# A change to a kernel

A Trainium2 kernel in raw Bass. Each change is traced through the code before it is run; then its result is given, and at the end why.

## The inputs

From the reference program:

~~~python
kernel_name = 'mk_decoder_postln_d1_seqx_r4_68b6b9'
~~~

The reference program's inputs, by name, type and shape:

~~~text
x: float32 [16, 112, 256]
ctx_1024: float32 [16, 375, 256]
L0_attn_ln0_w: float32 [256]
L0_attn_ln0_b: float32 [256]
L0_attn_ln1_w: float32 [4, 256]
L0_attn_ln1_b: float32 [4, 256]
L0_attn_ln2_w: float32 [4, 256]
L0_attn_ln2_b: float32 [4, 256]
L0_attn_time_decay: float32 [4, 256]
L0_attn_time_first: float32 [4, 256]
L0_attn_tmk: float32 [4, 256]
L0_attn_tmv: float32 [4, 256]
L0_attn_tmr: float32 [4, 256]
L0_attn_Wk: float32 [4, 256, 256]
L0_attn_Wv: float32 [4, 256, 256]
L0_attn_Wr: float32 [4, 256, 256]
L0_attn_Wo: float32 [4, 256, 256]
L0_attn_cmk: float32 [4, 256]
L0_attn_cmr: float32 [4, 256]
L0_attn_Wck: float32 [4, 1024, 256]
L0_attn_Wcv: float32 [4, 256, 1024]
L0_attn_Wcr: float32 [4, 256, 256]
L0_xattn_Wq: float32 [256, 256]
L0_xattn_bq: float32 [256]
L0_xattn_Wk: float32 [256, 256]
L0_xattn_bk: float32 [256]
L0_xattn_Wv: float32 [256, 256]
L0_xattn_bv: float32 [256]
L0_xattn_Wp: float32 [256, 256]
L0_xattn_bp: float32 [256]
L0_ffn_w_router: float32 [256, 8]
L0_ffn_w_gating: float32 [256, 8]
L0_ffn_w_gate: float32 [8, 256, 1024]
L0_ffn_w_up: float32 [8, 256, 1024]
L0_ffn_w_down: float32 [8, 1024, 256]
~~~

## The kernel

This version passes the check below. Parts that the changes do not touch are left out, as marked.

~~~python
from contextlib import ExitStack
import concourse.bass as bass
from concourse import mybir
from concourse.alu_op_type import AluOpType as ALU
FP32 = mybir.dt.float32
F32R = mybir.dt.float32r
ACT = mybir.ActivationFunctionType
AX = mybir.AxisListType
P = 128
B, T, C = 16, 112, 256
L, F = 4, 1024
CB = C // P
G = 4
GROUPS = B // G
STEPS = L * GROUPS
T1 = T + 1
# ... lines 17 to 20 left out
LN_EXP, EXP_TANH = "natural_log_exp_and_others", "exp_and_others"
FT = F // P
NAMES = ["ln1w", "ln1b", "tmk", "tmv", "tmr", "td", "u", "ln2w", "ln2b", "cmk", "cmr", "w", "pmk", "pmr"]
PRM = {n: i for i, n in enumerate(NAMES)}
NPRM, NPRM_IN = len(NAMES), NAMES.index("w")
S = 375
# ... lines 27 to 34 left out
N = B * T
TILES = N // P
# ... lines 37 to 52 left out
def load_half(engine, raw, io, e, h, loaded):
    f = slice(h * FB * P, (h + 1) * FB * P)
    for j, name in enumerate(("w_gate", "w_up")):
        w = io[name].rearrange("e (b p) f -> p e b f", p=P)
        engine.dma_start(raw[:, j * CB * FB * P:(j + 1) * CB * FB * P].rearrange("p (b f) -> p b f", b=CB),
                         w[:, e, :, f]).then_inc(loaded, 16)
    w = io["w_down"].rearrange("e (f p) c -> p e f c", p=P)
    engine.dma_start(raw[:, 2 * CB * FB * P:WH].rearrange("p (f c) -> p f c", f=FB),
                     w[:, e, h * FB:(h + 1) * FB, :]).then_inc(loaded, 16)
def load_context(engine, io, ct, ct_in, j):
    engine.dma_start(ct[j % 2], io["ctx_t"][:, :, j * CG * S:(j + 1) * CG * S]).then_inc(ct_in[j % 2], 16)
def rwkv_phase(nc, g, io, ctx):
    tiles = ExitStack()
    with tiles:
        def sb(name, shape, dt=FP32):
            return tiles.enter_context(nc.sbuf_tensor(name, shape, dt))
        def sem(name):
            return ctx.enter_context(nc.semaphore(name))
# ... lines 71 to 73 left out
        wckh, wckl = sb("wckh", [P, CB * F], F32R), sb("wckl", [P, CB * F], F32R)
        wcvh, wcvl = sb("wcvh", [P, FT * C], F32R), sb("wcvl", [P, FT * C], F32R)
        wcr = sb("wcr", [P, CB, C])
        prm = sb("prm", [P, L, CB, NPRM])
        eps, most = sb("eps", [P, 1]), sb("most", [P, 1])
        st = {k: sb(f"st{k}", [T, G // 2, 6]) for k in (0, 1, 2)}
        moments = {k: st[k][:].rearrange("p i (e n) -> p (i e) n", n=3) for k in (0, 1, 2)}
        mean = {k: moments[k][:, :, 1] for k in (0, 1, 2)}
        m2 = {k: moments[k][:, :, 2] for k in (0, 1, 2)}
        lnv = {k: sb(f"lnv{k}", [T, G]) for k in (0, 1, 2)}
# ... lines 84 to 90 stand in the diff
        ckh = sb("ckh", [P, CB, G * T], F32R)
        with nc.sbuf_tensor("mix_ck", [P, CB, G, T], FP32) as t:
            mixed["ck"] = t
        ckl = sb("ckl", [P, CB, G * T], F32R)
        with nc.sbuf_tensor("kf", [P, FT, G * T], FP32) as t:
            kf = [t[:, 2 * j:2 * j + 2] for j in range(FT // 2)]
# ... lines 97 to 101 left out
        ln0w, ln0b = sb("ln0w", [T, C]), sb("ln0b", [T, C])
        xn[1], h[1] = sb("xn1", [T, G, C]), sb("h1", [P, CB, G, T1])
        mixed.update({n: sb("mix_" + n, [P, CB, G, T]) for n in ("k", "v", "r")})
        kp = sb("kp", [P, CB, G, T1])
        v = sb("v", [P, CB, G, T])
        th = sb("th", [P, CB, G, T])
        pp = sb("pp", [P, CB, G, T1])
        reset = sb("reset", [P, G, T1])
        decay = sb("decay", [P, CB, G, T1])
# ... lines 111 to 114 left out
        e1b, e2b = sb("e1b", [P, CB, G, T1]), sb("e2b", [P, CB, G, T1])
        lnden, rec = e2b[:, :, :, 1:T1], e1b[:, :, :, 1:T1]
        aa = sb("aa", [P, CB, G, T1])
        bb = sb("bb", [P, CB, G, T1])
        pair = [tiles.enter_context(nc.psum_tensor(f"pair{i}", [P, 2, 512], FP32)) for i in range(4)]
        params_in = sem("params_in")
        x_in = [sem(f"x_in{c}") for c in range(GROUPS)]
        wexp_done, w_ready = sem("wexp_done"), sem("w_ready")
        w_in = {n: sem("w_in_" + n) for n in ("k", "v", "r", "o", "cr")}
        stage_in, whi_ready, wlo_ready = ({w: sem(f"{n}_{w}") for w in ("ck", "cv")}
                                          for n in ("stage_in", "whi_ready", "wlo_ready"))
        const_set = sem("const_set")
# ... lines 127 to 136 stand in the diff
        arg_ready, side_ready, exp_ready = sem("arg_ready"), sem("side_ready"), sem("exp_ready")
        den_ready, num_ready, denlog, rec_ready = sem("den_ready"), sem("num_ready"), sem("denlog"), sem("rec_ready")
        wkv_ready = sem("wkv_ready")
        wo_done = sem("wo_done")
        ck_done, relu_done, square_done = sem("ck_done"), sem("relu_done"), sem("square_done")
        kfh_ready, kfl_ready = sem("kfh_ready"), sem("kfl_ready")
        cr_done, cth_ready = sem("cr_done"), sem("cth_ready")
        cv_done, cq_done, x_done = sem("cv_done"), sem("cq_done"), sem("x_done")
        dve_step = sem("dve_step")
        KVR = (1, 2, 0)
        HIDDEN = (1, 0, 2, 1)
        def valid(m):
            return 0 <= m < STEPS
        g["wo_done"], g["x_done"] = wo_done, x_done
        def gpsimd(pool):
            for t in (h[1], h[2], e1b, e2b, aa):
                pool.memset(t[:, :, :, 0:1], 0.0).then_inc(const_set, 1)
            pool.memset(kp[:, :, :, 0:1], NEVER).then_inc(const_set, 1)
            pool.memset(eps[:], EPS).then_inc(const_set, 1)
            pool.memset(most[:], MOST).then_inc(const_set, 1)
            pool.memset(reset[:], 0.0).then_inc(const_set, 1)
            pool.memset(ident[:], 0.0).then_inc(const_set, 1)
            pool.wait_ge(const_set, 10)
            pool.memset(reset[:, :, 0:1], 2 * NEVER).then_inc(const_set, 1)
            pool.affine_select(out=ident[:], in_=ident[:], compare_op=ALU.not_equal, fill=1.0, base=0,
# ... lines 162 to 173 stand in the diff
                if l:
                    sp.wait_ge(whi_ready[name], l)
# ... lines 176 to 191 stand in the diff
            sp.dma_start(g["wkv"][:], io["wkv"]).then_inc(g["wkv_in"], 16)
            load_context(sp, io, g["ct"], g["ct_in"], 0)
        def vector(dve):
            attention_begins, attention = g["attention"]["vector"](dve)
            steps = [0]
            def did(ins):
# ... lines 198 to 200 left out
            def after(n):
                dve.wait_ge(dve_step, n)
            def chunk(m):
                c = m % GROUPS
                return x[:, c * G:(c + 1) * G, :]
            def param(m, b, name):
                return prm[:, m // GROUPS, b, PRM[name]:PRM[name] + 1]
            def stats(k, xc):
                for i in range(G // 2):
                    dve.bn_stats(st[k][:, i, :], xc[:, 2 * i:2 * i + 2, :].rearrange("p g c -> p c g"))\
                        .then_inc(lnstat[k], 1)
            def rsqrt(k, m):
                dve.wait_ge(lny0[k], m + 1)
                after(did(dve.tensor_tensor(yy[k][:], y0[k][:], y0[k][:], ALU.mult)))
                after(did(dve.scalar_tensor_tensor(yy[k][:], m2[k], C * EPS, yy[k][:], ALU.add, ALU.mult)))
                after(did(dve.scalar_tensor_tensor(rstd[k][:], yy[k][:], -3.0 * C, y0[k][:], ALU.add, ALU.mult)))
            def normalise(k, xc):
                for i in range(G):
                    n = did(dve.tensor_scalar(xc[:, i, :], xc[:, i, :], mean[k][:, i:i + 1], rstd[k][:, i:i + 1],
                                              ALU.subtract, ALU.mult))
                return n
# ... lines 222 to 238 stand in the diff
                    after(sums[m - 1])
                dve.wait_ge(h_ready[1], CB * (m + 1))
                return did(dve.tensor_tensor(tokens(diff), at(h[1], 1), at(h[1], 0), ALU.subtract))
            def mix1(m):
                after(difference(m))
                for name, mu in zip(("k", "v", "r"), ("tmk", "tmv", "tmr")):
                    for b in range(CB):
                        dve.scalar_tensor_tensor(mixed[name][:, b], diff[:, b], param(m, b, mu),
                                                 h[1][:, b, :, 0:T], ALU.mult, ALU.add).then_inc(mix1_ready, 1)
            def mix2(m, i, name, mu):
                for b in range(CB):
                    dve.wait_ge(past_ready, 2 * CB * m + CB * i + b + 1)
                    dve.scalar_tensor_tensor(mixed[name][:, b], h[2][:, b, :, 1:T1], param(m, b, mu),
# ... lines 252 to 258 left out
            def wkv_arguments(m):
                n = 0
                if m % GROUPS == 0:
                    for b in range(CB):
                        n = did(dve.tensor_scalar(decay[:, b], reset[:], param(m, b, "w"), None, ALU.add))
                    after(n)
                dve.wait_ge(k_out, m + 1)
                n = did(dve.tensor_tensor_scan(flat(pp), flat(decay), flat(kp), 0.0, ALU.add, ALU.max))
                du = rw[m % 2]
                after(n)
                dve.tensor_tensor(tokens(dp), at(pp, 0), at(pp, 1), ALU.subtract).then_inc(arg_ready, 1)
                dve.tensor_tensor(tokens(dk), at(kp, 1), at(pp, 1), ALU.subtract).then_inc(arg_ready, 1)
                for b in range(CB):
                    dve.scalar_tensor_tensor(du[:, b], kp[:, b, :, 1:T1], param(m, b, "u"),
                                             pp[:, b, :, 0:T], ALU.add, ALU.subtract).then_inc(arg_ready, 1)
            def wkv_sums(m):
                dve.wait_ge(exp_ready, 4 * m + 3)
                did(dve.tensor_tensor_scan(flat(bb), flat(e1b), flat(e2b), 0.0, ALU.mult, ALU.add))
                dve.wait_ge(v_out, m + 1)
                n = did(dve.tensor_tensor(at(aa, 1), at(e2b, 1), tokens(v), ALU.mult))
                after(n)
                did(dve.tensor_tensor_scan(flat(aa), flat(e1b), flat(aa), 0.0, ALU.mult, ALU.add))
            def wkv_denominator(m):
                dve.wait_ge(exp_ready, 4 * m + 4)
                dve.tensor_tensor(tokens(dp), tokens(eu), at(bb, 0), ALU.add).then_inc(den_ready, 1)
            sums = {}
            def wkv_numerator(m):
                du = rw[m % 2]
                after(did(dve.tensor_tensor(tokens(dk), tokens(eu), tokens(v), ALU.mult)))
                sums[m] = did(dve.tensor_tensor(tokens(du), tokens(dk), at(aa, 0), ALU.add))
            def wkv_gated(m):
                du = rw[m % 2]
                dve.wait_ge(th_ready, m + 1)
                after(sums[m])
                dve.scalar_tensor_tensor(du[:], th[:], 1.0, du[:], ALU.add, ALU.mult).then_inc(num_ready, 1)
            def wkv_out(m):
                dve.wait_ge(rec_ready, m + 1)
                dve.wait_ge(mix1_ready, 6 * min(m + 2, STEPS))
                if m:
                    dve.wait_ge(mix2_ready, 4 * m)
                after(did(dve.tensor_tensor(tokens(dk), tokens(dp), at(e1b, 1), ALU.mult)))
                n = did(dve.scalar_tensor_tensor(tokens(dk), tokens(dk), 2.0, at(e1b, 1), ALU.subtract, ALU.mult))
                dve.wait_ge(num_ready, m + 1)
                after(n)
                dve.scalar_tensor_tensor(tokens(rw[m % 2]), tokens(rw[m % 2]), -0.5, tokens(dk), ALU.mult, ALU.mult)\
                    .then_inc(wkv_ready, 1)
            def add_wkv(m):
                xc = chunk(m)
                dve.wait_ge(wo_done, m + 1)
                return did(dve.tensor_tensor(xc.rearrange("p (i g) c -> p i (g c)", i=2),
                                             xc.rearrange("p (i g) c -> p i (g c)", i=2), pair[0][0:T], ALU.add))
            def low_ck(m):
                dve.wait_ge(ckh_ready, m + 1)
                dve.tensor_tensor(ckl[:], mixed["ck"][:].rearrange("p b g t -> p b (g t)"), ckh[:], ALU.subtract)\
# ... lines 313 to 317 left out
            def low_weights(l, name, tile, high, used, per):
                dve.wait_ge(whi_ready[name], l + 1)
                if l:
                    dve.wait_ge(used, per * GROUPS * l)
                dve.tensor_tensor(tile[:], stage[name], high[:], ALU.subtract).then_inc(wlo_ready[name], 1)
            def gate_channel(m):
                for i in range(2):
# ... lines 325 to 328 left out
                    dve.scalar_tensor_tensor(cth[:, g2], cth[:, g2], 1.0,
                                             pair[3][0:T, i].rearrange("p (g c) -> p g c", c=C),
                                             ALU.add, ALU.mult).then_inc(cq_done, 1)
            def add_channel(m):
                xc = chunk(m)
                for i in range(2):
                    g2 = slice(2 * i, 2 * i + 2)
                    dve.wait_ge(cq_done, 2 * m + i + 1)
                    dve.scalar_tensor_tensor(xc[:, g2], cth[:, g2], 0.5, xc[:, g2], ALU.mult, ALU.add)\
# ... lines 338 to 341 left out
            dve.tensor_scalar(prm[:, :, :, pw:pw + 1], prm[:, :, :, pw:pw + 1], -1.0, None, ALU.mult).then_inc(w_ready, 1)
            for name in ("ln1w", "ln2w"):
                p = PRM[name]
                dve.tensor_scalar(prm[:, :, :, p:p + 1], prm[:, :, :, p:p + 1], UNIT, None, ALU.mult).then_inc(w_ready, 1)
            for name, mu in (("pmk", "cmk"), ("pmr", "cmr")):
                p, c = PRM[name], PRM[mu]
# ... lines 348 to 355 stand in the diff
                if valid(s + 1):
                    wkv_denominator(s + 1)
                    wkv_numerator(s + 1)
                if valid(s):
                    rsqrt(2, s)
                    set_shift(2)
                if valid(s - 1):
                    low_kf(s - 1, 3)
                if valid(s + 2):
                    mix1(s + 2)
                if valid(s + 1):
                    wkv_gated(s + 1)
                if valid(s):
                    mix2(s, 0, "cr", "cmr")
                if s == STEPS - 1:
                    mix2(s, 1, "ck", "cmk")
                if valid(s - 1):
                    gate_channel(s - 1)
                if valid(s) and s < STEPS - 1:
                    mix2(s, 1, "ck", "cmk")
                if valid(s - 1):
                    add_channel(s - 1)
                if valid(s):
# ... lines 379 to 392 stand in the diff
                    wkv_arguments(s + 2)
                if valid(s):
                    if s % GROUPS == 0:
                        low_weights(s // GROUPS, "cv", wcvl, wcvh, cv_done, 2)
                    low_kf(s, 0)
                if valid(s + 3):
                    rsqrt(1, s + 3)
                    set_shift(1)
                if valid(s + 2):
                    wkv_sums(s + 2)
# ... lines 403 to 406 left out
        def scalar(act):
            context_first, attention = g["attention"]["scalar"](act)
            def param(m, b, name):
                return prm[:, m // GROUPS, b, PRM[name]:PRM[name] + 1]
            def padded(t):
                return t.rearrange("p (g t) -> p g t", t=T)
            def rsqrt0(k, m):
                act.wait_ge(lnstat[k], G // 2 * (m + 1))
                act.activation(lnv[k][:], m2[k], ACT.Ln, bias=eps[0:T, :], scale=1.0 / C).then_inc(lnlog[k], 1)
                act.wait_ge(lnlog[k], m + 1)
                act.activation(y0[k][:], lnv[k][:], ACT.Exp, scale=-0.5).then_inc(lny0[k], 1)
            def norm_out(k, m, banks, w, b_):
                for b in range(CB):
                    act.wait_ge(turned[k], CB * m + b + 1)
                    act.activation(h[k][:, b, :, 1:T1], padded(banks[:, b, 0:G * T]), ACT.Identity,
                                   bias=param(m, b, b_), scale=param(m, b, w)).then_inc(h_ready[k], 1)
            def past(m, i, name, mu):
                act.wait_ge(h_ready[2], CB * (m + 1))
                if m:
                    act.wait_ge(*((cr_done, m) if name == "cr" else (ck_done, 4 * m)))
                for b in range(CB):
                    act.activation(mixed[name][:, b], h[2][:, b, :, 0:T], ACT.Copy, scale=param(m, b, mu))\
                        .then_inc(past_ready, 1)
# ... lines 430 to 437 stand in the diff
                act.wait_ge(kvr_done, 3 * m + which + 1)
                act.activation(dst, pair[KVR[which]][:, :, 0:G * T].rearrange("p b (g t) -> p b g t", t=T), func,
                               scale=scale).then_inc(done, 1)
            def high_ck(m):
                act.wait_ge(mix2_ready, 4 * m + 4)
                act.activation(ckh[:], mixed["ck"][:].rearrange("p b g t -> p b (g t)"), ACT.Copy).then_inc(ckh_ready, 1)
            def hidden(m, j):
                act.wait_ge(ck_done, 4 * m + j + 1)
# ... lines 446 to 448 left out
                act.activation(t, pair[HIDDEN[j]][:, :, 0:G * T], ACT.Relu).then_inc(relu_done, 1)
# ... lines 450 to 453 left out
            def high_weights(l, name, tile, used, per):
                act.wait_ge(stage_in[name], 16 * (l + 1))
                if l:
                    act.wait_ge(used, per * GROUPS * l)
                act.activation(tile[:], stage[name], ACT.Copy).then_inc(whi_ready[name], 1)
            def wkv_exp(m, what):
                act.wait_ge(arg_ready, 4 * m + (what + 1 if what < 2 else 4))
                if what == 0:
                    for b in range(CB):
                        act.activation(e1b[:, b, :, 1:T1], dp[:, b], ACT.Exp, bias=param(m, b, "w"))\
                            .then_inc(exp_ready, 1)
                elif what == 1:
                    act.activation(e2b[:, :, :, 1:T1], dk[:], ACT.Exp).then_inc(exp_ready, 1)
                else:
                    act.activation(eu[:], rw[m % 2][:], ACT.Relu, bias=most[:], scale=-1.0).then_inc(side_ready, 1)
                    act.wait_ge(side_ready, m + 1)
                    act.activation(eu[:], eu[:], ACT.Exp, bias=most[:], scale=-1.0).then_inc(exp_ready, 1)
            def reciprocal0(m):
                act.wait_ge(den_ready, m + 1)
                act.activation(lnden, dp[:], ACT.Ln).then_inc(denlog, 1)
                act.wait_ge(denlog, m + 1)
                act.activation(rec, lnden, ACT.Exp, scale=-1.0).then_inc(rec_ready, 1)
            def gate(m):
# ... lines 477 to 479 left out
                act.activation(cth[:], pair[3][0:T].rearrange("p i (g c) -> p (i g) c", c=C), ACT.Tanh,
                               scale=0.5).then_inc(cth_ready, 1)
            act.wait_ge(const_set, 12)
            act.wait_ge(params_in, 48)
            act.preload_act_table_set(LN_EXP)
            act.activation(prm[:, :, :, PRM["w"]:PRM["w"] + 1], prm[:, :, :, PRM["td"]:PRM["td"] + 1],
# ... lines 486 to 492 stand in the diff
                    norm_out(1, s + 2, pair[2], "ln1w", "ln1b")
                if valid(s):
                    normalise(2, s)
                if valid(s + 1):
                    reciprocal0(s + 1)
# ... lines 498 to 512 stand in the diff
                        context_first()
                if valid(s + 2):
                    if s + 2:
                        act.wait_ge(num_ready, s + 2)
                    out(s + 2, 1, v[:], v_out)
                if valid(s + 2) or valid(s):
                    act.preload_act_table_set(EXP_TANH)
                if valid(s + 2):
                    out(s + 2, 2, th[:], th_ready, ACT.Tanh, 0.5)
                if valid(s):
                    if s % GROUPS == 0:
                        high_weights(s // GROUPS, "cv", wcvh, cv_done, 2)
# ... lines 525 to 531 stand in the diff
                if valid(s + 2):
                    wkv_exp(s + 2, 0)
                    wkv_exp(s + 2, 1)
                if valid(s):
                    hidden(s, 1)
                if valid(s):
                    hidden(s, 2)
                if valid(s + 3):
                    normalise(1, s + 3)
                if valid(s + 2):
                    wkv_exp(s + 2, 2)
# ... lines 543 to 545 left out
        def tensor(pe):
            pe.wait_ge(const_set, 12)
            def turn(k, m, banks):
                pe.wait_ge(xn_ready[k], m + 1)
                for b in range(CB):
                    for i in range(G):
                        ins = pe.transpose(banks[:, b, i * T:(i + 1) * T], xn[k][:, i, b * P:(b + 1) * P],
                                           ident[0:T, 0:T])
                    ins.then_inc(turned[k], 1)
            def project(m, which, w, src, name):
                pe.wait_ge(w_in[name], 16 * (m // GROUPS + 1))
                for o in range(CB):
                    for b in range(CB):
                        if o == 0:
                            pe.wait_ge(mix1_ready, 6 * m + CB * which + b + 1)
                        ins = pe.matmul(pair[KVR[which]][:, o, 0:G * T], w[:, b, o * P:(o + 1) * P],
# ... lines 562 to 571 left out
            def hidden(m, j):
                banks = pair[HIDDEN[j]]
                for i in range(2):
                    n = 0
                    o = (2 * j + i) * P
                    for w, a in ((wckh, ckh), (wckl, ckh), (wckh, ckl)):
# ... lines 578 to 583 left out
                ins.then_inc(ck_done, 1)
            def channel_out(m, pairs):
                for p in pairs:
                    pe.wait_ge(kfl_ready, FT // 2 * m + p + 1)
                    for i in range(G):
                        for f in range(2):
                            j = 2 * p + f
                            for n, (a, w) in enumerate(((kfh[:, j], wcvh), (kfh[:, j], wcvl), (kfl[p][:, f], wcvh))):
                                ins = pe.matmul(pair[3][0:T, i // 2, (i % 2) * C:(i % 2 + 1) * C],
# ... lines 593 to 597 left out
            for s in range(-3, STEPS + 1):
                m = s
                if valid(m):
# ... lines 601 to 603 left out
                    else:
                        pe.wait_ge(th_ready, 2)
                    tokens_out(pair[0], rw[m % 2], wo, wkv_ready, m, 1).then_inc(wo_done, 1)
# ... lines 607 to 612 left out
                if valid(m):
                    if m and s < 1:
                        pe.wait_ge(v_out, m)
                    turn(1, m, pair[2])
                if s == STEPS - 1:
                    turn(2, s, pair[0])
# ... lines 619 to 622 left out
                if valid(m) and s < STEPS - 1:
                    turn(2, m, pair[0])
                m = s + 2
                if valid(m):
                    if m == 1:
                        pe.wait_ge(k_out, 1)
# ... lines 629 to 632 left out
                    elif m:
                        pe.wait_ge(th_ready, 1)
                    project(m, 2, wr, mixed["r"], "r")
                m = s
                if valid(m):
# ... lines 638 to 640 left out
                    tokens_out(pair[3], mixed["cr"], wcr, mix2_ready, 4 * m, CB).then_inc(cr_done, 1)
                    pe.wait_ge(wlo_ready["ck"], m // GROUPS + 1)
                    pe.wait_ge(ckh_ready, m + 1)
                    if valid(m + 2):
                        pe.wait_ge(k_out, m + 3)
                    hidden(m, 0)
                    if valid(m + 2):
                        pe.wait_ge(th_ready, m + 3)
                    hidden(m, 1)
                    if valid(m + 2):
                        pe.wait_ge(v_out, m + 3)
# ... lines 652 to 655 left out
def attention_phase(nc, g, io, ctx):
    tiles = ExitStack()
    with tiles:
        def sb(name, shape, dt=FP32):
            return tiles.enter_context(nc.sbuf_tensor(name, shape, dt))
        def sem(name):
            return ctx.enter_context(nc.semaphore(name))
# ... lines 663 to 669 left out
        rowh, rowl, bias = (sb(n, [P, 3, C], F32R) for n in ("rowh", "rowl", "bias"))
# ... lines 671 to 685 left out
        lnv, y0, yy, rstd, shift = ({i: sb(f"{n}{i}", [T, G]) for i in (1, 2)}
# ... lines 687 to 709 left out
        lnstat, lnlog, lny0, shift_ready = ({i: sem(f"{n}{i}") for i in (1, 2)}
# ... lines 711 to 716 left out
        dve_step = sem("adve_step")
# ... lines 718 to 721 left out
        def gpsimd(pool):
            pool.wait_ge(g["wo_done"], STEPS)
# ... lines 724 to 738 left out
        def sync(sp):
            xv = io["x"].rearrange("b t c -> t b c")
            def load_x(c):
                sp.dma_start(xin[c % 2][:], xv[:, c * G:(c + 1) * G, :]).then_inc(xin_in[c % 2], 16)
            sp.wait_ge(g["wo_done"], STEPS)
            sp.wait_ge(rows_set, 2)
            for j, name in enumerate(("bk", "bq", "bp")):
                sp.dma_start(rows[0:2, j, :], io[name].partition_broadcast(2)).then_inc(rows_in, 16)
            sp.dma_start(bv[:], io["bv"]).then_inc(bv_in, 16)
            for tile, name in ((wq, "wq"), (wp, "wp")):
                sp.dma_start(tile[:], io[name]).then_inc(w_in, 16)
            load_context(sp, io, ct, ct_in, 1)
            sp.wait_ge(g["x_done"], 2 * STEPS)
            load_x(0)
            load_x(1)
            sp.dma_start(g["wrt"][:], io["wrt"]).then_inc(g["wrt_in"], 16)
            load_half(sp, g["raw"][0], io, 0, 0, g["raw_in"][0])
            for j in range(2, B // CG):
                sp.wait_ge(ctl_ready, CG * (j - 1))
                load_context(sp, io, ct, ct_in, j)
                if j * CG % G == 0 and j * CG // G >= 2:
                    c = j * CG // G
                    sp.wait_ge(sum_done, c - 1)
                    load_x(c)
            for c in range(GROUPS):
                sp.wait_ge(x2_ready, c + 1)
                sp.dma_start(io["x2"].rearrange("(s t) c -> t s c", t=T)[:, c * G:(c + 1) * G, :],
                             x[:, c * G:(c + 1) * G, :]).then_inc(g["x2_kept"], 16)
        def vector(dve):
# ... lines 768 to 772 left out
            def after(n):
                dve.wait_ge(dve_step, n)
            def chunk(c):
                return x[:, c * G:(c + 1) * G, :]
# ... lines 777 to 784 left out
            def split_rows(j, n):
# ... lines 786 to 790 left out
                dve.scalar_tensor_tensor(bias[:, r], rowl[:, r], ident[:, 1:2], rowm[:, r], ALU.mult, ALU.add)\
# ... lines 792 to 829 left out
            def stats(i, c):
                xc = chunk(c)
                for j in range(G // 2):
                    dve.bn_stats(st[i][:, j, :], xc[:, 2 * j:2 * j + 2, :].rearrange("p g c -> p c g"))\
                        .then_inc(lnstat[i], 1)
            def rsqrt(i, c):
                dve.wait_ge(lny0[i], c + 1)
                after(did(dve.tensor_tensor(yy[i][:], y0[i][:], y0[i][:], ALU.mult)))
                after(did(dve.scalar_tensor_tensor(yy[i][:], m2[i], C * EPS, yy[i][:], ALU.add, ALU.mult)))
                after(did(dve.tensor_scalar(yy[i][:], yy[i][:], UNIT, 1.5, ALU.mult, ALU.add)))
                after(did(dve.tensor_tensor(rstd[i][:], yy[i][:], y0[i][:], ALU.mult)))
                dve.scalar_tensor_tensor(shift[i][:], mean[i], -1.0, rstd[i][:], ALU.mult, ALU.mult)\
                    .then_inc(shift_ready[i], 1)
            def add_input(c):
                dve.wait_ge(xin_in[c % 2], 16 * (c // 2 + 1))
                dve.tensor_tensor(chunk(c), chunk(c), xin[c % 2][:], ALU.add).then_inc(sum_done, 1)
                dve.wait_ge(sum_done, c + 1)
                stats(1, c)
# ... lines 848 to 869 left out
            def add_attention(c):
                dve.wait_ge(pj_done, c + 1)
                dve.tensor_tensor(chunk(c), chunk(c), tiles(abanks), ALU.add).then_inc(x2_added, 1)
                dve.wait_ge(x2_added, c + 1)
                stats(2, c)
# ... lines 875 to 880 left out
            def low_weights(j):
                dve.wait_ge(g["wh_ready"], j + 1)
                dve.tensor_tensor(part(g["wl"][0], j), part(g["raw"][0], j), part(g["wh"][0], j), ALU.subtract)\
                    .then_inc(g["wl_ready"], 1)
# ... lines 885 to 893 left out
            def groups():
                dve.wait_ge(mask_set, 3)
                for n in range(SLOTS):
# ... lines 897 to 913 left out
                    if i == 0 and c1 is not None:
                        rsqrt(1, c1)
# ... lines 916 to 921 left out
                    if i == 3 and c2 is not None:
                        rsqrt(2, c2)
                    if B < n < B + GROUPS:
                        split_x2(n - B - 1)
                        low_weights(n - B - 1)
            return begin, groups
        def scalar(act):
            def v_out(s):
# ... lines 930 to 936 left out
            def rsqrt0(i, c):
                act.wait_ge(lnstat[i], G // 2 * (c + 1))
                act.activation(lnv[i][:], m2[i], ACT.Ln, bias=eps[0:T, :], scale=1.0 / C).then_inc(lnlog[i], 1)
                act.wait_ge(lnlog[i], c + 1)
                act.activation(y0[i][:], lnv[i][:], ACT.Exp, scale=-0.5).then_inc(lny0[i], 1)
            def normalise(i, c, done):
                act.wait_ge(shift_ready[i], c + 1)
                for j in range(c * G, (c + 1) * G):
                    ins = act.activation(x[:, j, :], x[:, j, :], ACT.Identity, bias=shift[i][:, j % G:j % G + 1],
                                         scale=rstd[i][:, j % G:j % G + 1])
                ins.then_inc(done, 1)
# ... lines 948 to 951 left out
            def high_weights(j):
                if j == 0:
                    act.wait_ge(g["raw_in"][0], 48)
                act.activation(part(g["wh"][0], j), part(g["raw"][0], j), ACT.Copy).then_inc(g["wh_ready"], 1)
# ... lines 956 to 963 left out
            def begin():
                act.wait_ge(g["wo_done"], STEPS)
# ... lines 966 to 969 left out
            def groups():
                act.wait_ge(const_set, 4)
                v_out(0)
                for n in range(SLOTS):
# ... lines 974 to 979 left out
                    if i == 0 and c1 is not None:
                        rsqrt0(1, c1)
                    if i == 3 and c2 is not None:
                        rsqrt0(2, c2)
# ... lines 984 to 986 left out
                    if n + 1 < B:
                        v_out(n + 1)
# ... lines 989 to 994 left out
                    if i == 0 and c1 is not None:
                        normalise(1, c1, x1_ready)
                        act.wait_ge(x1_turned, CB * (c1 + 1))
                        act.activation(xt[:], qbanks[:, :, 0:G * T], ACT.Copy).then_inc(xt_ready, 1)
                    if i == 3 and c2 is not None:
                        normalise(2, c2, x2_ready)
                    if B <= n < B + GROUPS - 1:
                        x2_out(n - B)
                        high_weights(n - B)
# ... lines 1004 to 1006 left out
        def tensor(pe):
            def add_bias(out, j, tokens):
                return pe.matmul(out, onesr[:, 0:tokens], bias[:, j, :], start=False, stop=True)
# ... lines 1010 to 1120 left out
def expert_phase(nc, g, io):
    ctx = ExitStack()
    with ctx:
        def sb(name, shape, dt=FP32):
            return ctx.enter_context(nc.sbuf_tensor(name, shape, dt))
        def sem(name):
            return ctx.enter_context(nc.semaphore(name))
# ... lines 1128 to 1142 left out
        lnv, y0, yy, rstd, shift = (sb(n, [P, TILES]) for n in ("flnv", "fy0", "fyy", "frstd", "fshift"))
# ... lines 1144 to 1153 left out
        lnstat, lnlog, lny0, shift_ready, out_ready, out_stored = (sem(n) for n in (
            "flnstat", "flnlog", "flny0", "fshift_ready", "out_ready", "out_stored"))
        dve_step = sem("fdve_step")
# ... lines 1157 to 1184 left out
        def _(sp):
            load_half(sp, raw[1], io, 0, 1, raw_in[1])
            with sp.Fori(1, E) as e:
                for h in range(2):
                    sp.wait_ge(wh_ready, SPLIT_E * e - SPLIT_E + 3 * h + 3)
                    sp.wait_ge(wl_ready, SPLIT_E * e - SPLIT_E + 3 * h + 3)
                    load_half(sp, raw[h], io, e, h, raw_in[h])
            sp.wait_ge(x2_kept, 16 * GROUPS)
            sp.dma_start(xk[:], io["x2"].rearrange("(k p) c -> p k c", p=P)).then_inc(xk_in, 16)
            for c in range(GROUPS):
                k = slice(tiles(c).start, tiles(c).stop)
                sp.wait_ge(out_ready, c + 1)
                sp.dma_start(io["out"].rearrange("b t c -> (b t) c").rearrange("(k p) c -> p k c", p=P)[:, k, :],
# ... lines 1198 to 1200 left out
        def _(dve):
# ... lines 1202 to 1206 left out
            def after(n):
                dve.wait_ge(dve_step, n)
# ... lines 1209 to 1213 left out
            def low_weights(e, h, j):
                reached(dve, wh_ready, e * SPLIT_E + 3 * h + j + 1)
                reached(dve, down_done, e * DOWN_E + downs(h * GROUPS - GROUPS))
                dve.tensor_tensor(part(wl[h], j), part(raw[h], j), part(wh[h], j), ALU.subtract).then_inc(wl_ready, 1)
# ... lines 1218 to 1264 left out
            def expert(e):
                for t in range(STEPS_E):
                    for f in range(FB):
# ... lines 1268 to 1271 left out
                        if f == 1 and t % GROUPS and not (isinstance(e, int) and e == E - 1 and t > GROUPS):
                            e_, h_ = following(e, t // GROUPS)
                            low_weights(e_, h_, t % GROUPS - 1)
# ... lines 1275 to 1278 left out
            def final_stats(c):
                k = tiles(c)
                xc = xk[:, k.start:k.stop, :]
                dve.wait_ge(xk_in, 16)
                dve.wait_ge(acc_done, (E - 1) * ACC_E + accs(STEPS_E - GROUPS + c) + len(k))
                after(did(dve.tensor_tensor(xc, xc, acc[:, k.start:k.stop, :], ALU.add)))
# ... lines 1285 to 1292 left out
            def final_scale(c):
# ... lines 1294 to 1299 left out
                dve.scalar_tensor_tensor(shift[:, k], mv[:, k, 0], -1.0, rstd[:, k], ALU.mult, ALU.mult)\
                    .then_inc(shift_ready, 1)
# ... lines 1302 to 1315 left out
        def _(act):
            def high_weights(e, h, j):
                if j == 0:
                    act.wait_ge(raw_in[h], 48 * e + 48)
                reached(act, down_done, e * DOWN_E + downs(h * GROUPS - GROUPS))
                act.activation(part(wh[h], j), part(raw[h], j), ACT.Copy).then_inc(wh_ready, 1)
# ... lines 1322 to 1328 left out
            def expert(e):
                for t in range(STEPS_E):
                    w = columns(t % GROUPS).stop - columns(t % GROUPS).start
                    for f in range(FB):
# ... lines 1333 to 1338 left out
                        if f == 1 and t % GROUPS and not (isinstance(e, int) and e == E - 1 and t > GROUPS):
                            e_, h_ = following(e, t // GROUPS)
                            high_weights(e_, h_, t % GROUPS - 1)
            act.preload_act_table_set(LN_EXP)
# ... lines 1343 to 1352 left out
            act.preload_act_table_set(LN_EXP)
            def rsqrt0(c):
                k = slice(tiles(c).start, tiles(c).stop)
                act.wait_ge(lnstat, c + 1)
                act.activation(lnv[:, k], mv[:, k, 1], ACT.Ln, bias=eps[:]).then_inc(lnlog, 1)
                act.wait_ge(lnlog, c + 1)
                act.activation(y0[:, k], lnv[:, k], ACT.Exp, scale=-0.5).then_inc(lny0, 1)
            def final_norm(c):
                act.wait_ge(shift_ready, c + 1)
                for k in tiles(c):
                    ins = act.activation(acc[:, k, :], xk[:, k, :], ACT.Identity, bias=shift[:, k:k + 1],
                                         scale=rstd[:, k:k + 1])
                ins.then_inc(out_ready, 1)
            rsqrt0(0)
            rsqrt0(1)
            for c in range(GROUPS):
                final_norm(c)
                if c + 2 < GROUPS:
                    rsqrt0(c + 2)
# ... lines 1372 to 1421 left out
def build(nc, io):
    with ExitStack() as ctx:
        g = {
            "x": ctx.enter_context(nc.sbuf_tensor("x", [T, B, C], FP32)),
            "ident": ctx.enter_context(nc.sbuf_tensor("ident", [P, P], FP32)),
            "raw": [ctx.enter_context(nc.sbuf_tensor(f"raw{i}", [P, WH], FP32)) for i in range(2)],
            "ct_in": [ctx.enter_context(nc.semaphore(f"ct_in{i}")) for i in range(2)],
            "wkv_in": ctx.enter_context(nc.semaphore("wkv_in")),
            "raw_in": [ctx.enter_context(nc.semaphore(f"raw_in{i}")) for i in range(2)],
            "x2_kept": ctx.enter_context(nc.semaphore("x2_kept")),
# ... lines 1432 to 1434 left out
        g["stage"] = {"ck": g["raw"][0][:, 0:CB * F], "cv": g["raw"][1][:, 0:CB * F]}
# ... lines 1436 to 1439 left out
        rwkv = rwkv_phase(nc, g, io, phases)
# ... lines 1441 to 1446 left out
        attention = g["attention"] = attention_phase(nc, g, io, phases)
# ... lines 1448 to 1467 left out
        expert_phase(nc, g, io)
def lay_out(inputs):
# ... lines 1470 to 1474 left out
    out = {"x": a["x"], "ln0_w": a["attn_ln0_w"], "ln0_b": a["attn_ln0_b"]}
    for n, name in (("k", "Wk"), ("v", "Wv"), ("r", "Wr"), ("o", "Wo"), ("ck", "Wck"), ("cr", "Wcr"), ("cv", "Wcv")):
        out["w_" + n] = rows(np.swapaxes(a["attn_" + name], -1, -2))
    prm = [a["attn_" + n] for n in ("ln1_w", "ln1_b", "tmk", "tmv", "tmr", "time_decay", "time_first", "ln2_w",
# ... lines 1479 to 1490 left out
def kernel(**inputs):
# ... lines 1492 to 1495 left out
    io = {n: nc.dram_tensor(f"in_{n}", a.shape, mybir.dt.from_np(a.dtype), kind="ExternalInput").ap()
          for n, a in arrays.items()}
    io["x2"] = nc.dram_tensor("x2_kept", (N, C), FP32, kind="Internal").ap()
    io["out"] = nc.dram_tensor("out_x", (B, T, C), FP32, kind="ExternalOutput").ap()
# ... lines 1500 to 1502 left out
~~~

## The check

Each version is built for the chip and then run in the instruction-level simulator with its race detector on. The run must end, and the outputs must be finite and agree with the reference within bounds. A version can fail by a data race, a semaphore race, a deadlock, NaN or inf, wrong values, a read of memory that it has not written, or a refusal by the build. The simulator fills memory that was never written with NaN and refuses most reads of bytes that still belong to an earlier tile.

## Change 1, to the kernel above

~~~diff
--- before.py
+++ after.py
@@ -84,7 +84,7 @@
         y0 = {k: sb(f"y0{k}", [T, G]) for k in (0, 1, 2)}
         yy = {k: sb(f"yy{k}", [T, G]) for k in (0, 1, 2)}
         rstd = {k: sb(f"rstd{k}", [T, G]) for k in (0, 1, 2)}
-        shift = {k: sb(f"shift{k}", [T, G]) for k in (1, 2)}
+        shift = {k: sb(f"shift{k}", [T, G]) for k in (0, 1, 2)}
         xn, h, mixed = {}, {}, {}
         xn[2], h[2] = sb("xn2", [T, G, C]), sb("h2", [P, CB, G, T1])
         mixed["cr"] = sb("mix_cr", [P, CB, G, T])
@@ -127,10 +127,10 @@
         lnstat = {k: sem(f"lnstat{k}") for k in (0, 1, 2)}
         lnlog = {k: sem(f"lnlog{k}") for k in (0, 1, 2)}
         lny0 = {k: sem(f"lny0{k}") for k in (0, 1, 2)}
-        xn_ready = {k: sem(f"xn_ready{k}") for k in (1, 2)}
+        xn_ready = {k: sem(f"xn_ready{k}") for k in (0, 1, 2)}
         turned = {k: sem(f"turned{k}") for k in (1, 2)}
         h_ready = {k: sem(f"h_ready{k}") for k in (1, 2)}
-        shift_ready = {k: sem(f"shift_ready{k}") for k in (1, 2)}
+        shift_ready = {k: sem(f"shift_ready{k}") for k in (0, 1, 2)}
         mix1_ready, mix2_ready, past_ready = sem("mix1_ready"), sem("mix2_ready"), sem("past_ready")
         ckh_ready, ckl_ready = sem("ckh_ready"), sem("ckl_ready")
         kvr_done, k_out, v_out, th_ready = sem("kvr_done"), sem("k_out"), sem("v_out"), sem("th_ready")
@@ -162,12 +162,13 @@
                                pattern=[[-1, P]], channel_multiplier=1).then_inc(const_set, 1)
         def sync(sp):
             xv = io["x"].rearrange("b t c -> t b c")
-            for c in range(GROUPS):
+            def load_x(c):
                 sp.dma_start(x[:, c * G:(c + 1) * G, :], xv[:, c * G:(c + 1) * G, :]).then_inc(x_in[c], 16)
-                if c == 0:
-                    sp.dma_start(ln0w[:], io["ln0_w"].partition_broadcast(T)).then_inc(params_in, 16)
-                    sp.dma_start(ln0b[:], io["ln0_b"].partition_broadcast(T)).then_inc(params_in, 16)
-                    sp.dma_start(prm[:, :, :, 0:NPRM_IN], io["prm"]).then_inc(params_in, 16)
+            load_x(0)
+            sp.dma_start(ln0w[:], io["ln0_w"].partition_broadcast(T)).then_inc(params_in, 16)
+            sp.dma_start(ln0b[:], io["ln0_b"].partition_broadcast(T)).then_inc(params_in, 16)
+            sp.dma_start(prm[:, :, :, 0:NPRM_IN], io["prm"]).then_inc(params_in, 16)
+            load_x(1)
             uses = (("k", wk, kvr_done, 3), ("v", wv, kvr_done, 3), ("r", wr, kvr_done, 3), ("o", wo, wo_done, 1),
                     ("cr", wcr, cr_done, 1))
             def load_stage(l, name):
@@ -176,16 +177,18 @@
                     sp.wait_ge(wlo_ready[name], l)
                 sp.dma_start(stage[name], io["w_" + name][l].rearrange("p b c -> p (b c)")).then_inc(stage_in[name], 16)
             for l in range(STEPS // GROUPS):
+                load_stage(l, "ck")
                 if l:
-                    load_stage(l, "ck")
                     load_stage(l, "cv")
+                else:
+                    load_x(2)
                 for n, tile, used, per in uses:
                     if l:
                         sp.wait_ge(used, per * GROUPS * l)
                     w = io["w_" + n][l].rearrange("p b c -> p (b c)")
                     sp.dma_start(tile[:].rearrange("p b c -> p (b c)"), w).then_inc(w_in[n], 16)
                     if l == 0 and n == "r":
-                        load_stage(l, "ck")
+                        load_x(3)
                 if l == 0:
                     load_stage(l, "cv")
             sp.wait_ge(wlo_ready["cv"], STEPS // GROUPS)
@@ -222,17 +225,18 @@
             def set_shift(k):
                 dve.scalar_tensor_tensor(shift[k][:], mean[k], -1.0, rstd[k][:], ALU.mult, ALU.mult)\
                     .then_inc(shift_ready[k], 1)
-            def first_norm(m):
+            def scale_and_bias(m):
                 xc = chunk(m)
-                dve.wait_ge(x_in[m], 16)
-                stats(0, xc)
-                rsqrt(0, m)
-                after(normalise(0, xc))
-                dve.wait_ge(params_in, 48)
                 n = did(dve.scalar_tensor_tensor(xc, xc, UNIT, ln0w[:].unsqueeze(1).broadcast_to([T, G, C]),
                                                  ALU.mult, ALU.mult))
                 after(n)
                 after(did(dve.tensor_tensor(xc, xc, ln0b[:].unsqueeze(1).broadcast_to([T, G, C]), ALU.add)))
+            def input_stats(m):
+                dve.wait_ge(x_in[m], 16)
+                stats(0, chunk(m))
+            def input_norm(m):
+                dve.wait_ge(xn_ready[0], m)
+                scale_and_bias(m)
             def difference(m):
                 if m:
                     dve.wait_ge(kvr_done, 3 * m)
@@ -348,8 +352,44 @@
                 dve.tensor_scalar(prm[:, :, :, p:p + 1], prm[:, :, :, c:c + 1], -1.0, 1.0, ALU.mult, ALU.add)\
                     .then_inc(w_ready, 1)
             dve.wait_ge(w_ready, 5)
-            first_norm(0)
-            for s in range(-3, STEPS + 1):
+            input_stats(0)
+            rsqrt(0, 0)
+            after(normalise(0, chunk(0)))
+            dve.wait_ge(params_in, 48)
+            scale_and_bias(0)
+            stats(1, chunk(0))
+            input_stats(1)
+            rsqrt(1, 0)
+            set_shift(1)
+            rsqrt(0, 1)
+            set_shift(0)
+            input_stats(2)
+            low_weights(0, "ck", wckl, wckh, ck_done, 4)
+            mix1(0)
+            input_norm(1)
+            stats(1, chunk(1))
+            rsqrt(0, 2)
+            set_shift(0)
+            input_stats(3)
+            wkv_arguments(0)
+            rsqrt(1, 1)
+            set_shift(1)
+            wkv_sums(0)
+            wkv_denominator(0)
+            wkv_numerator(0)
+            mix1(1)
+            wkv_gated(0)
+            wkv_out(0)
+            input_norm(2)
+            stats(1, chunk(2))
+            rsqrt(0, 3)
+            set_shift(0)
+            wkv_arguments(1)
+            rsqrt(1, 2)
+            set_shift(1)
+            input_norm(3)
+            wkv_sums(1)
+            for s in range(STEPS + 1):
                 if valid(s):
                     after(add_wkv(s))
                     stats(2, chunk(s))
@@ -379,14 +419,12 @@
                     low_ck(s)
                     if s == STEPS - 1:
                         attention_begins()
-                    if s % GROUPS == 0:
+                    if s and s % GROUPS == 0:
                         low_weights(s // GROUPS, "ck", wckl, wckh, ck_done, 4)
                 if valid(s + 3):
                     if s + 3 >= GROUPS:
                         dve.wait_ge(x_done, 2 * (s + 3 - GROUPS + 1))
                     stats(1, chunk(s + 3))
-                if s + 4 < GROUPS:
-                    first_norm(s + 4)
                 if valid(s + 1):
                     wkv_out(s + 1)
                 if valid(s + 2):
@@ -430,8 +468,9 @@
             def normalise(k, m):
                 act.wait_ge(shift_ready[k], m + 1)
                 xc = x[:, (m % GROUPS) * G:(m % GROUPS + 1) * G, :]
+                dst = xn[k] if k else xc
                 for i in range(G):
-                    ins = act.activation(xn[k][:, i, :], xc[:, i, :], ACT.Identity, bias=shift[k][:, i:i + 1],
+                    ins = act.activation(dst[:, i, :], xc[:, i, :], ACT.Identity, bias=shift[k][:, i:i + 1],
                                          scale=rstd[k][:, i:i + 1])
                 ins.then_inc(xn_ready[k], 1)
             def out(m, which, dst, done, func=ACT.Copy, scale=1.0):
@@ -486,7 +525,40 @@
                            ACT.Exp).then_inc(wexp_done, 1)
             act.wait_ge(w_ready, 5)
             rsqrt0(0, 0)
-            for s in range(-3, STEPS + 1):
+            high_weights(0, "ck", wckh, ck_done, 4)
+            rsqrt0(1, 0)
+            rsqrt0(0, 1)
+            normalise(1, 0)
+            norm_out(1, 0, pair[2], "ln1w", "ln1b")
+            normalise(0, 1)
+            rsqrt0(0, 2)
+            out(0, 0, kp[:, :, :, 1:T1], k_out)
+            rsqrt0(1, 1)
+            out(0, 1, v[:], v_out)
+            wkv_exp(0, 0)
+            wkv_exp(0, 1)
+            wkv_exp(0, 2)
+            normalise(1, 1)
+            norm_out(1, 1, pair[2], "ln1w", "ln1b")
+            act.preload_act_table_set(EXP_TANH)
+            out(0, 2, th[:], th_ready, ACT.Tanh, 0.5)
+            act.preload_act_table_set(LN_EXP)
+            reciprocal0(0)
+            normalise(0, 2)
+            rsqrt0(0, 3)
+            out(1, 0, kp[:, :, :, 1:T1], k_out)
+            act.wait_ge(num_ready, 1)
+            out(1, 1, v[:], v_out)
+            act.preload_act_table_set(EXP_TANH)
+            out(1, 2, th[:], th_ready, ACT.Tanh, 0.5)
+            act.preload_act_table_set(LN_EXP)
+            rsqrt0(1, 2)
+            normalise(0, 3)
+            wkv_exp(1, 0)
+            wkv_exp(1, 1)
+            wkv_exp(1, 2)
+            normalise(1, 2)
+            for s in range(STEPS + 1):
                 if valid(s):
                     rsqrt0(2, s)
                 if valid(s + 2):
@@ -498,15 +570,11 @@
                 if valid(s):
                     norm_out(2, s, pair[0], "ln2w", "ln2b")
                     past(s, 0, "cr", "pmr")
-                if s < 0:
-                    rsqrt0(1, s + 3)
-                if s + 4 < GROUPS:
-                    rsqrt0(0, s + 4)
                 if valid(s + 2):
                     out(s + 2, 0, kp[:, :, :, 1:T1], k_out)
                 if valid(s):
                     past(s, 1, "ck", "pmk")
-                    if s % GROUPS == 0:
+                    if s and s % GROUPS == 0:
                         high_weights(s // GROUPS, "ck", wckh, ck_done, 4)
                     high_ck(s)
                     if s == STEPS - 1:
@@ -525,7 +593,7 @@
                     gate(s)
                 if valid(s + 2) or valid(s):
                     act.preload_act_table_set(LN_EXP)
-                if s >= 0 and valid(s + 3):
+                if valid(s + 3):
                     rsqrt0(1, s + 3)
                 if valid(s):
                     hidden(s, 0)
~~~

### Trace

1. The hunks in order.
 - `shift` gains key 0: one `[T, G]` FP32 tile.
 - `xn_ready` and `shift_ready` gain key 0: two semaphores.
 - Sync: `load_x(c)` replaces the x loop; chunks 2 and 3 load later, and stage `ck` for layer 0 loads earlier.
 - Vector: `first_norm` becomes `scale_and_bias`, `input_stats` and `input_norm`; `input_norm(m)` waits `xn_ready[0]` at m.
 - Vector: trips -3 to -1 become a straight prologue, and the loop starts at 0.
 - Vector loop: layer 0 `low_weights("ck")` and `first_norm(s + 4)` leave.
 - Scalar: `normalise` writes `x` in place when k is 0.
 - Scalar: a matching prologue; the early `rsqrt0` calls and layer 0 `high_weights("ck")` leave the loop.
 - Scalar: `s >= 0 and` is dropped from the `rsqrt0(1, s + 3)` condition.

2. New tile. `shift[0]` is 4 FP32 per partition, 16 bytes of data. Growth is small and the total cannot be formed. The tile is on T = 112 partitions, legal as a `[P, 1]` bias slice on ScalarE, as `shift[1]` already is. Its writer is `set_shift(0)`. The two extra semaphores are cheap against the 256 on the core, of which some are reserved, though the total in use is not visible.

3. Sync order. `load_x(0)`, three parameter loads (`params_in` reaches 48), `load_x(1)`, then `load_stage(0, "ck")`, whose waits stand under `if l`, then `load_x(2)`, the k, v and r weights, `load_x(3)`, o, cr, and `load_stage(0, "cv")`. For l = 0 nothing here waits on a compute engine. Each chunk has its own semaphore `x_in[c]`, so a DMA finishing out of order cannot satisfy another chunk's wait. This part cannot block the start.

4. Vector prologue, first calls. `input_stats(0)` waits `x_in[0]` at 16 and raises `lnstat[0]` to 2. Scalar `rsqrt0(0, 0)` waits `lnstat[0]` at 2 and raises `lny0[0]` to 1. `rsqrt(0, 0)` passes. `after(normalise(0, chunk(0)))` is the vector engine's own helper: it uses `mean[0]` and `rstd[0]` directly and touches no `shift_ready`. `scale_and_bias(0)` ends in `after(...)`, so `stats(1, chunk(0))` reads finished data. `lnstat[1]` becomes 2.

5. Does `input_stats(1)` overwrite `st[0]` too early? The readers are `m2[0]` in scalar `rsqrt0(0, 0)`, complete because `lny0[0]` was waited on, and in vector `rsqrt`, whose results were waited on through `after`. The `mean[0]` reads in `normalise` were waited on as well; its last instruction's count covers the earlier ones on this strict FIFO queue. Closed. `lnstat[0]` is now 4.

6. Vector `rsqrt(1, 0)` needs `lny0[1]` at 1. Scalar issues `rsqrt0(0, 0)`, `high_weights(0, "ck")`, `rsqrt0(1, 0)`, `rsqrt0(0, 1)`. `high_weights` waits only `stage_in["ck"]` at 16, which step 3 supplies. So `lny0[1]` reaches 1 and `lny0[0]` reaches 2. Vector then executes `set_shift(1)` (`shift_ready[1]` = 1), `rsqrt(0, 1)`, and `set_shift(0)`. That is the first `set_shift(0)` in the program, so `shift_ready[0]` = 1.

7. Next on vector, `input_stats(2)` rewrites `st[0]` straight after `set_shift(0)` reads `mean[0]`. Is this a hazard? It is a write after a read on one strict FIFO engine; the skill's VectorE page warns of read-after-write, and says a next instruction normally starts after the pipe empties. No stale read follows in this direction from that warning. Whether the detector objects is not settled by it. Left as a small doubt.

8. Scalar continues: `normalise(1, 0)` waits `shift_ready[1]` at 1, passes, and raises `xn_ready[1]` to 1. TensorE's first transposes then run (its loop still starts at -3), and `norm_out(1, 0, ...)` waits `turned[1]` at 1 and 2 and raises `h_ready[1]` to 2. The next scalar call is `normalise(0, 1)`.

9. What does `normalise(0, 1)` wait for? The line is `act.wait_ge(shift_ready[k], m + 1)`. With k = 0 and m = 1 that is `shift_ready[0] >= 2`. The count left by step 6 is 1. Is there an increment for chunk 0? Chunk 0 went through the vector helper in step 4 with no `set_shift(0)`, so none came from it.

10. Where does the second increment come from? On vector after the first `set_shift(0)`: `input_stats(2)`, `low_weights(0, "ck", ...)`, `mix1(0)`, `input_norm(1)`, `stats(1, chunk(1))`, `rsqrt(0, 2)`, then `set_shift(0)`. Test each for passage. `low_weights` waits `whi_ready["ck"]` at 1, supplied by scalar `high_weights`. `mix1(0)` waits `h_ready[1]` at 2, supplied in step 8. `input_norm(1)` executes `dve.wait_ge(xn_ready[0], 1)`.

11. Who increments `xn_ready[0]`? Only scalar `normalise(0, m)` through `ins.then_inc(xn_ready[k], 1)`. Its first call is `normalise(0, 1)`, held by step 9. So vector at `input_norm(1)` needs scalar past `normalise(0, 1)`, and scalar there needs a vector `set_shift(0)` issued after `input_norm(1)`. Each engine issues in order, so neither can skip. The cycle is closed.

12. Could an unseen line supply the missing count? `shift_ready[0]` did not exist before this change, the left-out lines are untouched by it, and the printed incrementer is `set_shift(k)`; its printed calls with k = 0 are the three in the prologue, after chunks 1, 2 and 3. The totals confirm it: three increments, while `normalise(0, 3)` asks for 4. By contrast `xn_ready[0]` is consistent, with `input_norm(1)` asking for 1 after the first scalar normalisation. The offset is only on the `shift_ready` side.

13. Remaining places, briefly. The in-place `dst = xn[k] if k else xc` is element for element, with input and output the same slice, and legal. Layer 0 `low_weights("ck")` and `high_weights("ck")` now occur once, in the prologue, and `if s and ...` keeps the later layers' counts. The loop's `rsqrt0(1, s + 3)` begins with 3, after prologue calls 0, 1, 2. TensorE, unchanged, stalls waiting for `xn_ready[1]` at 2 for chunk 1, so it offers no way out.

14. Weighing. The stall between scalar `normalise(0, 1)` and vector `input_norm(1)` occurs on every schedule, in the prologue. No ordering gap seen before it is certain; the write-after-read of step 7 is only a doubt. The forecast is a deadlock: scalar waiting for `shift_ready[0]` at 2 with the count at 1, vector waiting for `xn_ready[0]` at 1 with the count at 0.

Verdict before the run: it deadlocks (chance of passing: 2 in 100).

### Result

The version failed with a data race.

~~~text
RaceCondition: Single-core race (core 0)
WRITE(st0) without proper synchronization with prior op READ(st0) which is DVE instruction #28, but this WRITE is only synchronized with DVE instructions through #27.
Prior Instruction I-237 : DVE TensorScalarPtr wait:S[dve_step]>=15 out=[dt.float32@shift0_set:[[4, 112], [1, 4]]] in=[dt.float32@st0_set+1:[[12, 112], [3, 4]], -1, dt.float32@rstd0_set:[[4, 112], [1, 4]]] op0=AluOpType.mult reverse0=False op1=AluOpType.mult reverse1=False apply_transpose=False is_tensor_scalar_addr=False is_scalar_tensor_tensor=True is_tensor_tensor_scan=False negate_second_output=False  update:S[shift_ready0]++1
Current Instruction I-239 : DVE BNStats wait:S[x_in2]>=16 out=[dt.float32@st0_set:[[12, 112], [1, 6]]] in=[dt.float32@x_set+2048:[[4096, 112], [1, 256], [256, 2]]]  update:S[lnstat0]++1
~~~

## Trying a fix

Step 7 met this pair: I-237, DVE #28, is `set_shift(0)` reading `mean[0]` in `st0`; I-239 is `bn_stats` of `input_stats(2)`, synchronized only through #27. A repair can make `input_stats` wait on `shift_ready[0]`, and must lower the scalar wait that steps 9 to 12 found one too high.

~~~diff
--- before.py
+++ after.py
@@ -234,4 +234,6 @@
             def input_stats(m):
                 dve.wait_ge(x_in[m], 16)
+                if m > 1:
+                    dve.wait_ge(shift_ready[0], m - 1)
                 stats(0, chunk(m))
             def input_norm(m):
@@ -467,5 +469,5 @@
                         .then_inc(past_ready, 1)
             def normalise(k, m):
-                act.wait_ge(shift_ready[k], m + 1)
+                act.wait_ge(shift_ready[k], m + 1 if k else m)
                 xc = x[:, (m % GROUPS) * G:(m % GROUPS + 1) * G, :]
                 dst = xn[k] if k else xc
~~~

`input_stats(2)` and `input_stats(3)` wait for counts 1 and 2, which the `set_shift(0)` calls just before them supply, so `st0` is free. Scalar `normalise(0, m)` asks for 1, 2 and 3, exactly the three increments, so the cycle with `input_norm` opens. No tile is added. The reordered prologue otherwise traces through on its printed waits; the left-out TensorE lines and tile aliases are the remaining risk, a moderate one. Chance of passing: 84 in 100.

The patched version passed the check.

The run confirms that no race or deadlock remains and that the values agree; the patched version was not run on a chip. The patch cures both faults, the race and the stall, in one run, so neither hunk was tested alone. The change keeps its split prologue. The new wait makes `input_stats(2)` and `input_stats(3)` start after the `set_shift(0)` just before them, an overlap that cannot be kept while both use `st[0]`. The try says that a repair must lower the scalar wait, which is too strong: a `set_shift(0)` for chunk 0 would supply the missing count instead, with the waits in `input_stats` raised by one and one added for chunk 1.

## Why change 1 failed

The rule that decides the case, applied by the message itself, is that a write after a read on VectorE still needs a wait or an explicit drain that reaches the read. Before the change, `after(normalise(0, xc))` in `first_norm` covered the last vector reads of `st[0]` before the next chunk's statistics.

The second fault follows another rule: a wait must count only increments that its key receives, and chunk 0 gives key 0 none.

On a chip, the VectorE page says the next instruction does not start until the pipe empties, but adds that one that is not held starts earlier; the staleness it measured is read-after-write. The runs do not show whether this write after a read does harm on a chip. The version as a whole would still hang a chip on the deadlock, by the printed waits (not run).

The trace in hindsight. Step 7 found the exact pair and left it as "a small doubt". It leaned on strict FIFO issue and the pipe drain, although the same VectorE page warns that a next op that is not held starts earlier. The `after(did(...))` waits in `rsqrt` show that same-engine order is not taken for granted.

Step 14 then called the write-after-read only a doubt, though the missing wait is fixed in the code and met before the stall. Steps 9 to 12 hold: that deadlock is real in the printed lines, the first run stopped before it, and the patched version removes it with `m + 1 if k else m`.

Step 13 names the wrong wait for TensorE: `pe.wait_ge(v_out, m)` stands before `turn(1, m, pair[2])` for chunk 1, and the first `v_out` comes from scalar `out(0, 1, v[:], v_out)`, which is issued after `normalise(0, 1)`. Its conclusion that TensorE offers no way out still holds. Step 5's closure stands.

To carry over. To carry over: when a VectorE helper that ended in a wait on its own engine's counter is split so that its last read only signals another engine, check that VectorE waits on that signal, or on another count that is ordered after the read, or has an explicit drain, before it rewrites the buffer; VectorE's queue order alone does not satisfy this checker.
